# A change to a kernel

A Trainium2 kernel in raw Bass. Each change is traced through the code before it is run; then its result is given, and at the end why.

## The inputs

From the reference program:

~~~python
kernel_name = 'mk_adaln_ffn_d2_seqx_r2_a3fd0e'
~~~

The reference program's inputs, by name, type and shape:

~~~text
x: float32 [32, 128, 2048]
itok_B_3_7: int32 [32]
itok_B_0_7: int32 [32]
itok_B_2182_4065: int32 [32]
_lenS: int32 [32]
L0_cond_A: float32 [8, 2048, 16]
L0_cond_B: float32 [8, 16, 2048]
L0_ffn_up: float32 [16, 128, 512]
L0_ffn_down: float32 [16, 512, 128]
L0_ffn_perm: int32 [2048]
L1_cond_W_sess: float32 [8, 128, 256]
L1_cond_b_sess: float32 [8, 256]
L1_cond_W2: float32 [256, 128]
L1_cond_b2: float32 [128]
L1_ffn_qweight: int32 [2048, 1536]
L1_ffn_weight_scale: float32 [2048, 1]
L1_ffn_weight_zero_point: float32 [2048, 1]
L1_ffn_bias: float32 [2048]
~~~

## The kernel

This version passes the check below. Parts that the changes do not touch are left out, as marked.

~~~python
from contextlib import ExitStack
import numpy as np
import concourse.bass as bass
from concourse import mybir
# ... lines 5 to 10 stand in the diff
P = 128
B, C, D = 32, 128, 2048
NA, R = 8, 16
H, M = 16, 512
NS, HID = 8, 256
NK = D // P
GB = 4
GT = GB * C
NG = B // GB
HQ = 4
NQ = H // HQ
MT = M // P
KG = 7 * R
NIT = NQ * NG
# ... lines 25 to 30 stand in the diff
    if isinstance(i, int) and not 0 <= i2 < LAST:
        return None
# ... lines 33 to 44 stand in the diff
def build(nc, xT, adown, bdown, up, down, w_sess, b_sess, w2, b2, qw, dense, perm, perm_row,
          adapter, session, chan_len, time_len, ident, expand, rows, out):
    with ExitStack() as top:
        def sem(name):
            return top.enter_context(nc.semaphore(name))
        def sb(ctx, name, shape, dt):
            return ctx.enter_context(nc.sbuf_tensor(name, shape, dt))
# ... lines 52 to 58 stand in the diff
        rows_sb = sb(top, "rows_sb", [P, 2], F32)
        perm_sb = sb(top, "perm_sb", [P, NK], I32)
        shift = sb(top, "shift", [P, NK], I32)
        ysum = sb(top, "ysum", [P, STEPS], F32)
        dense_sb = sb(top, "dense_sb", [P, 3, NK], F32)
        nzero = sb(top, "nzero", [P, NK], F32)
        st01 = ExitStack()
        x_idx = sb(st01, "x_idx", [P, NIT, HQ], I32)
# ... lines 67 to 73 stand in the diff
        w2l = sb(st01, "w2l", [P, 2, P], F32R)
        dwt = sb(st01, "dwt", [P, HQ, 2, MT, P], F32R)
        gw = sb(st01, "gw", [P, HQ, NA, M], BF16)
        bxw = sb(st01, "bxw", [P, 2, GT], BF16)
        xt = sb(st01, "xt", [P, 2, HQ, GT], F32)
        psum = top.enter_context(nc.psum_tensor("psum", [P, 8, 512], F32))
        s_small = sem("small_loaded")
        s_tab = sem("tables_ready")
        s_up = sem("up_loaded")
# ... lines 83 to 95 stand in the diff
        s_bsp = sem("bx_split")
        s_bst = sem("bx_stored")
# ... lines 98 to 105 stand in the diff
        s_ph1 = sem("stage0_done")
        st0 = ExitStack()
        up_sb = sb(st0, "up_sb", [P, 2, M], F32)
# ... lines 109 to 130 stand in the diff
        cl_i = sb(st0, "cl_i", [P, B], I32)
        tl_i = sb(st0, "tl_i", [P, B], I32)
        pr_i = sb(st0, "pr_i", [P, D], I32)
        bs_sb = sb(st0, "bs_sb", [P, 2, NS], F32)
        seq = sb(st0, "seq", [P, NS, B], F32)
        pmod = sb(st0, "pmod", [P, NK], I32)
        st0.close()
        st1 = ExitStack()
        xch_ = sb(st1, "x1c_h", [P, 2, GB, HQ * P], F32R)
# ... lines 140 to 152 stand in the diff
        DN, TX, YP, TY = (psum[:, b, :] for b in range(4, 8))
# ... lines 154 to 160 stand in the diff
        s_idx = sem("step_idx_ready")
        s_u = sem("hidden_product")
        s_gl = sem("gelu_done")
        s_gs = sem("gelu_split")
        s_dn = sem("down_product")
        s_x1 = sem("x1_ready")
        s_tx = sem("x1_turned")
# ... lines 168 to 170 left out
        s_gl1 = sem("mixer_gelu")
        s_gh1 = sem("mixer_high")
        s_gs1 = sem("mixer_split")
        s_m2 = sem("y_product")
        s_yb = sem("y_bias_added")
# ... lines 176 to 182 stand in the diff
        yr = sb(st2, "yr", [P, 4, GT], F32)
        yh = sb(st2, "yh", [P, 4, GT], F32R)
        yl = sb(st2, "yl", [P, 4, GT], F32R)
        ones = sb(st2, "ones", [P, P], F32)
# ... lines 187 to 213 left out
        def wait_y_used(eng, g, half, k):
            hh = 2 * g + half
            if k >= 4:
                wait(eng, s_yu, hh * (NK - 1) + k - 3)
            elif not (isinstance(hh, int) and hh == 0):
                if k < 3:
                    eng.wait_ge(s_yu, (hh - 1) * (NK - 1) + k + NK - 3)
# ... lines 221 to 225 left out
        def _(sp):
            for dst, src in ((perm_sb, perm), (ad_i, adapter), (se_i, session), (cl_i, chan_len),
                             (tl_i, time_len), (rows_sb, rows), (ident_sb, ident),
                             (expand_sb, expand), (pr_i, perm_row), (b2_sb, b2)):
                sp.dma_start(dst[:], src[:]).then_inc(s_small, 16)
            sp.dma_start(bs_sb[:].rearrange("p a b -> p (a b)"), b_sess[:]).then_inc(s_small, 16)
            sp.dma_start(dense_sb[:].rearrange("p a b -> p (a b)"), dense[:]).then_inc(s_small, 16)
            sp.dma_start(w2raw[:].rearrange("p a b -> p (a b)"), w2[:]).then_inc(s_small, 16)
# ... lines 234 to 258 stand in the diff
            for q in range(NQ):
                for hq in range(HQ):
                    h = q * HQ + hq
# ... lines 262 to 287 stand in the diff
            def load_half(g, half):
                for k in range(NK):
                    n = k % 4
                    it = g + NG * (k // HQ)
                    it = it if isinstance(it, int) else sp.snap(it)
                    wait(sp, s_ysp, (2 * g + half) * NK + k - 3)
                    sp.dma_start(yr[:, n, :],
                                 y_dram[bass.ds(it, 1), :, k % HQ, :].rearrange("o p t -> (o p) t")).then_inc(s_yld[n], 16)
                    if 6 <= k < 14 and not (isinstance(g, int) and g == 0 and half == 0):
                        load_x1(g, half, k - 6)
            def load_x1(g, half, n):
                row = g * D + (half - 1) * 8 * P + n * P
                row = row if isinstance(row, int) else sp.snap(row)
                if n == 0 and isinstance(g, int):
                    sp.wait_ge(s_qf, NK)
                wait(sp, s_o, (2 * g + half - 1) * 8 + n - 3)
                sp.dma_start(x1r[:, n % 4, :], x1_dram[bass.ds(row, P), :]).then_inc(s_x1l[n % 4], 16)
# ... lines 305 to 311 left out
            for n in range(8):
                sp.wait_ge(s_os[n], 16 * NG * 2)
        @block.gpsimd
        def _(pool):
            pool.wait_ge(s_small, SMALL)
            for k in range(NK):
                nc.gpsimd.indirect_dma_start(
                    arow[:, k, :], None, adown[:],
                    bass.IndirectOffsetOnAxis(ap=perm_sb[:, k:k + 1], axis=0)).then_inc(s_apg, 16)
            pool.wait_ge(s_apg, 16 * NK)
            pool.wait_ge(s_tab, 1)
            def gather_x(it, par, n):
                nc.gpsimd.tensor_copy(sx_idx[:, par, :], x_idx[:, bass.ds(it, 1), :].rearrange("p o h -> p (o h)")).then_inc(s_idx, 1)
                pool.wait_ge(s_idx, n)
                pool.sem_inc(s_seen, 1)
                for hq in range(HQ):
                    nc.gpsimd.indirect_dma_start(
                        xt[:, par, hq, :], None, xT[:],
                        bass.IndirectOffsetOnAxis(ap=sx_idx[:, par, hq:hq + 1], axis=0)).then_inc(s_xld[par], 16)
            def gather_w(it, par, n):
                nc.gpsimd.tensor_copy(sw_idx[:, par, :], w_idx[:, bass.ds(it, 1), :].rearrange("p o h -> p (o h)")).then_inc(s_idx, 1)
                pool.wait_ge(s_idx, n)
                pool.sem_inc(s_seen, 1)
                for b in range(GB):
# ... lines 336 to 372 stand in the diff
            pool.wait_ge(s_ph2, 4)
            for k in range(NK):
                wait(pool, s_qf, k - 1)
                nc.gpsimd.indirect_dma_start(
                    qraw[:, k % 2, :], None, qw[:],
                    bass.IndirectOffsetOnAxis(ap=perm_sb[:, k:k + 1], axis=0)).then_inc(s_q[k % 2], 16)
            with pool.Fori(0, 2 * NG) as hh:
                for n in range(8):
                    row = pool.snap(hh * 8 * P + n * P)
                    pool.wait_ge(s_o, hh * 8 + n + 1)
                    pool.sem_inc(s_seen, 1)
                    pool.dma_start(out[bass.ds(row, P), :], dt_[:, n, :]).then_inc(s_os[n], 16)
# ... lines 385 to 416 stand in the diff
            chosen = [None] * GB
            def hidden(i, k, part):
                u = U[(k + part) % 2]
                for m in range(2):
                    for b in range(GB):
                        col = (2 * part + m) * P
                        g_tile = gw[0:KG, k % HQ, bass.ds(chosen[b], 1), col:col + P].rearrange("p o m -> p (o m)")
# ... lines 424 to 430 stand in the diff
                if now:
                    if k % HQ == 0:
                        for b in range(GB):
                            col = (2 * i + k // HQ) * GB + b
# ... lines 435 to 438 left out
                    wait(pe, s_gl, 2 * s)
                    hidden(i, k, 0)
                if tx:
                    j = UNROLL * tx[0] + tx[1]
                    pe.wait_ge(s_x1, j + 1)
                    wait(pe, s_xl, j)
                    for b in range(GB):
                        mm = nc.tensor.transpose(TX[:, b * C:(b + 1) * C],
                                                 xt[:, tx[1] // HQ, tx[1] % HQ, b * C:(b + 1) * C], ident_sb[:])
                    mm.then_inc(s_tx, 1)
                if now:
# ... lines 450 to 460 stand in the diff
                    for m in range(MT):
                        for w, a in ((0, ah), (1, ah), (0, al)):
                            mm = nc.tensor.matmul(DN, dwt[:, hq, w, m, :], a[:, dn[1] % 2, m // 2, m % 2, :],
                                                  start=(n == 0), stop=(n == 3 * MT - 1))
                            n += 1
                    mm.then_inc(s_dn, 1)
                if ty:
# ... lines 468 to 476 stand in the diff
                    if b == 0:
                        pe.wait_ge(s_wld[par], 16 * GB * (m1[0] + 1))
                        pe.wait_ge(s_xl, v + GB)
                    if now:
                        pe.wait_ge(s_gl, 2 * s + 1)
                    else:
                        pe.wait_ge(s_gl, 2 * STEPS)
                        pe.wait_ge(s_gl1, v - 1)
                    u = U[k % 2]
                    for x in range(2):
                        n = 0
                        for w, a in ((0, xch_), (1, xch_), (0, xcl_)):
                            mm = nc.tensor.matmul(u[:, x, :], ws[:, par, b, w, x * P:(x + 1) * P],
                                                  a[:, par, b, :], start=(n == 0), stop=(n == 2))
                            n += 1
                    mm.then_inc(s_m1, 1)
                if m2:
# ... lines 494 to 503 stand in the diff
            pe.sem_inc(s_m2, CREDIT)
            step_loop(pe, step, 8)
            pe.sem_inc(s_ph2, 1)
            pe.wait_ge(s_ph2, 4)
            for b in range(B):
                pe.wait_ge(s_sd, b + 2)
                bank = b // GB
                mm = nc.tensor.matmul(psum[:, bank, b % GB * C:(b % GB + 1) * C], ones[:], sdiag[:, b % 2, :],
                                      start=True, stop=True)
                mm.then_inc(s_sm, 1)
            def dense_group(g):
                for half in range(2):
                    for k in range(NK):
                        pe.wait_ge(s_qf, k + 1)
                        pe.wait_ge(s_ysp, g * 2 * NK + half * NK + k + 1)
                        for n in range(8):
                            if k == 0:
                                if half == 0 and isinstance(g, int):
                                    pe.wait_ge(s_se, n + 1)
                                else:
                                    pe.wait_ge(s_t, g * NK + half * 8 + n - 7)
# ... lines 525 to 527 left out
                            mm = nc.tensor.matmul(psum[:, n, :], q_sb[:, k, col:col + P], yl[:, k % 4, :],
                                                  start=False, stop=(k == NK - 1))
                            if k == NK - 1:
                                mm.then_inc(s_acc, 1)
                            elif n == 7:
                                mm.then_inc(s_yu, 1)
# ... lines 534 to 537 left out
        def _(act):
            act.wait_ge(s_wsp, 1)
            act.dma_start(ws_dram[0:NS * C, :].rearrange("(s c) h -> c s h", c=C),
                          wsp[:].rearrange("p s x h -> p s (x h)").bitcast(F32)).then_inc(s_wst, 16)
            act.dma_start(ws_dram[NS * C:NS * C + 1, :], zrow[:]).then_inc(s_wst, 16)
            def prepare(g):
# ... lines 544 to 573 stand in the diff
                s = UNROLL * i + k
                wait(act, s_dn, s - 1)
# ... lines 576 to 582 stand in the diff
                if now:
                    act.wait_ge(s_u, 2 * s + 1)
                    gelu(i, k, 0)
                if tx:
                    j = UNROLL * tx[0] + tx[1]
                    act.wait_ge(s_tx, j + 1)
                    if tx[1] % HQ == 0:
                        wait(act, s_m1, j - HQ)
                    dst = xch_[:, tx[1] // HQ, :, tx[1] % HQ * P:(tx[1] % HQ + 1) * P]
                    nc.scalar.activation(dst, TX.rearrange("p (b t) -> p b t", b=GB), ACT.Copy).then_inc(s_xh, 1)
                if now:
                    act.wait_ge(s_u, 2 * s + 2)
                    gelu(i, k, 1)
# ... lines 596 to 603 stand in the diff
                    wait(act, s_gs1, v)
                    b = UNROLL * (m1[0] % (NG // 2)) + m1[1]
                    for x in range(2):
                        a = nc.scalar.activation(raw[:, 2, x, :], U[k % 2][:, x, :], ACT.Gelu,
                                                 bias=bias_v[:, x, bass.ds(b, 1)])
                    a.then_inc(s_gl1, 1)
# ... lines 610 to 627 stand in the diff
                act.wait_ge(s_sm, GB * (bank + 1))
                nc.scalar.activation(sum_sb[:, bank, :], psum[:, bank, :], ACT.Copy).then_inc(s_se, 1)
            def unpack(k):
                act.wait_ge(s_qb, k + 1)
                nc.scalar.activation(q_sb[:, k, :], qraw[:, k % 2, :], ACT.Copy).then_inc(s_qf, 1)
            def y_high(g, half, k):
                act.wait_ge(s_yld[k % 4], 16 * (8 * g + 4 * half + k // 4 + 1))
                wait_y_used(act, g, half, k)
                nc.scalar.activation(yh[:, k % 4, :], yr[:, k % 4, :], ACT.Copy).then_inc(s_yh, 1)
# ... lines 637 to 659 left out
        def _(dve):
# ... lines 661 to 690 left out
            v.tensor_tensor(wsp[:, :, 1, :], wraw[:], wsp[:, :, 0, :].bitcast(F32), ALU.subtract).then_inc(s_wsp, 1)
# ... lines 692 to 701 left out
            v.tensor_copy(seq[:, 0, :], seq[:, 1, :]).then_inc(s_tab, 1)
            dve.wait_ge(s_tab, 1)
            dve.wait_ge(s_apg, 16 * NK)
            base = done
# ... lines 706 to 755 stand in the diff
                    wait(dve, s_ty, v3)
                    b = UNROLL * (ym_item[0] % (NG // 2)) + ym_item[1]
# ... lines 758 to 763 stand in the diff
                    low(k % 2, 0, s_gs)
                if tx:
                    j = UNROLL * tx[0] + tx[1]
                    dve.wait_ge(s_xh, j + 1)
                    cols = slice(tx[1] % HQ * P, (tx[1] % HQ + 1) * P)
                    par = tx[1] // HQ
                    v.tensor_tensor(xcl_[:, par, :, cols], TX.rearrange("p (b t) -> p b t", b=GB),
                                    xch_[:, par, :, cols].bitcast(F32), ALU.subtract).then_inc(s_xl, 1)
# ... lines 772 to 783 stand in the diff
            dve.sem_inc(s_ph2, 1)
            dve.wait_ge(s_ph2, 4)
            v.memset(ones[:], 1.0).then_inc(s_sd, 1)
            n_tot = 0
            ys = ysum[:].rearrange("p (q b) -> p q b", b=B)
            for a, b in ((ys[:, 0, :], ys[:, 1, :]), (ytot[:], ys[:, 2, :]), (ytot[:], ys[:, 3, :])):
                v.tensor_tensor(ytot[:], a, b, ALU.add).then_inc(s_tot, 1)
                n_tot += 1
                dve.wait_ge(s_tot, n_tot)
            for b in range(B):
                wait(dve, s_sm, b - 1)
                v.tensor_scalar(sdiag[:, b % 2, :], ident_sb[:], ytot[:, b:b + 1], None, ALU.mult).then_inc(s_sd, 1)
# ... lines 796 to 799 left out
            def y_low(g, half, k):
                dve.wait_ge(s_yh, (2 * g + half) * NK + k + 1)
                v.tensor_tensor(yl[:, k % 4, :], yr[:, k % 4, :], yh[:, k % 4, :].bitcast(F32),
                                ALU.subtract).then_inc(s_ysp, 1)
            def zero_point(g, half):
                last_g = g - 1 if half == 0 else g
                for n in range(8):
                    nn = 8 * (1 - half) + n
                    dve.wait_ge(s_acc, (2 * g + half - 1) * 8 + n + 1)
                    wait(dve, s_os[n], 16 * (2 * g + half - 1))
# ... lines 810 to 880 left out
~~~

## The check

Each version is built for the chip and then run in the instruction-level simulator with its race detector on. The run must end, and the outputs must be finite and agree with the reference within bounds. A version can fail by a data race, a semaphore race, a deadlock, NaN or inf, wrong values, a read of memory that it has not written, or a refusal by the build. The simulator fills memory that was never written with NaN and refuses most reads of bytes that still belong to an earlier tile. The race detector takes semaphore waits and drains, with what follows from them, as order. Queue order serves between TensorE's matmuls and transposes, except in the row-tile case below; on another engine it does not order a compute instruction's write after an earlier compute instruction's read, whatever the distance. It also counts as data races, when nothing orders them, two engines on one PSUM bank and 32-partition quadrant, reads included; two matmuls from different row tiles of one tiling mode into one bank and quadrant; and two Pool instructions in which different Q7 cores both read or both write the same 16 partitions, the cores being counted from each operand's start partition. A wait on an engine's compute instruction covers its earlier compute instructions. Most reads of SBUF or PSUM bytes last written under another tensor's name are refused, padding included.

## Change 1, to the kernel above

~~~diff
--- before.py
+++ after.py
@@ -5,6 +5,7 @@
 F32 = mybir.dt.float32
 F32R = mybir.dt.float32r
 BF16 = mybir.dt.bfloat16
+F16 = mybir.dt.float16
 I32 = mybir.dt.int32
 ALU = mybir.AluOpType
 ACT = mybir.ActivationFunctionType
@@ -25,6 +26,8 @@
 STEPS = NIT * HQ
 UNROLL = 8
 LAST = STEPS // UNROLL
+AHEAD = 2
+KC = NK // HQ
 CREDIT = 1
 def earlier(i, k, lag):
     i2, k2 = i + (k - lag) // UNROLL, (k - lag) % UNROLL
@@ -33,12 +36,15 @@
     return i2, k2
 def step_loop(engine, body, tail):
     for k in range(UNROLL):
-        body(0, k)
-    with engine.Fori(1, LAST) as i:
+        body(0, k, k // HQ + AHEAD)
+    with engine.Fori(1, (NG - AHEAD) // 2) as i:
         for k in range(UNROLL):
-            body(i, k)
+            body(i, k, 2 * i + (k // HQ + AHEAD))
+    with engine.Fori((NG - AHEAD) // 2, LAST) as i:
+        for k in range(UNROLL):
+            body(i, k, None)
     for k in range(tail):
-        body(LAST, k)
+        body(LAST, k, None)
 def wait(engine, sem, count):
     if not (isinstance(count, int) and count <= 0):
         engine.wait_ge(sem, count)
@@ -52,7 +58,6 @@
         g_dram = nc.dram_tensor("g_parts", [H, 3, R, NA, M], BF16).ap()
         bx_dram = nc.dram_tensor("bx_parts", [NG, P, GT], BF16).ap()
         ws_dram = nc.dram_tensor("ws_parts", [NS * C + 1, 2 * HID], F32).ap()
-        dw_dram = nc.dram_tensor("down_parts", [H, P, 2 * MT * P], F32).ap()
         y_dram = nc.dram_tensor("y_rows", [NIT, P, HQ, GT], F32).ap()
         x1_dram = nc.dram_tensor("x1_rows", [NG * D, GT], F32).ap()
         ident_sb = sb(top, "ident_sb", [P, P], F32)
@@ -67,7 +72,7 @@
         w_idx = sb(st01, "w_idx", [P, NIT, GB], I32)
         ad_v = sb(st01, "ad_v", [P, NIT, GB], I32)
         time_f = sb(st01, "time_f", [P, B], F32)
-        permrow_f = sb(st01, "permrow_f", [P, D], F32)
+        permrow_f = sb(st01, "permrow_f", [P, D], F16)
         bias_v = sb(st01, "bias_v", [P, 2, B], F32)
         b2_sb = sb(st01, "b2_sb", [P, 1], F32)
         w2h = sb(st01, "w2h", [P, 2, P], F32R)
@@ -83,13 +88,15 @@
         s_bld = sem("b_loaded")
         s_apg = sem("a_rows_loaded")
         s_acol = sem("a_tiles_picked")
-        s_xc = [sem(f"x_chunk_loaded{c}") for c in range(4)]
+        s_xc = [sem(f"x_chunk_loaded{c}") for c in range(2)]
         s_xcu = sem("x_chunk_used")
         s_draw = sem("down_loaded")
+        s_dpart = sem("down_part_made")
         s_gmm = sem("g_product")
         s_ghi = sem("g_high")
         s_gsp = sem("g_split")
         s_gst = sem("g_stored")
+        s_bxa = sem("bx_chunk_added")
         s_bxe = sem("bx_copied")
         s_sel = sem("select_ready")
         s_bxs = sem("bx_selected")
@@ -98,8 +105,6 @@
         s_wsp = sem("w_split")
         s_wst = sem("w_stored")
         s_dhi = sem("down_high")
-        s_dsp = sem("down_split")
-        s_dst = sem("down_stored")
         s_dv = sem("vector_step")
         s_bmid = sem("bx_middle")
         s_tot = sem("y_totals")
@@ -109,22 +114,13 @@
         arow = sb(st0, "arow", [P, NK, P], F32)
         acol = sb(st0, "acol", [P, 2, P], F32)
         zrow = sb(st0, "zrow", [1, 2 * HID], F32)
-        bcol = sb(st0, "bcol", [P, NK, P], F32)
-        xch = sb(st0, "xch", [P, 4, 4, GT], F32)
         gpart = sb(st0, "gpart", [P, 3, 2, M], BF16)
         grest = sb(st0, "grest", [P, 2, M], F32)
-        bx_sb = sb(st0, "bx_sb", [P, GT], F32)
-        bxp = sb(st0, "bxp", [P, 3, GT], BF16)
-        bxrest = sb(st0, "bxrest", [P, GT], F32)
-        sel = sb(st0, "sel", [P, GB, P], F32)
-        expand_sb = sb(st0, "expand_sb", [P, P], F32)
-        amask = sb(st0, "amask", [P, B], F32)
         cmask = sb(st0, "cmask", [P, B], F32)
         w_row = sb(st0, "w_row", [P, 2, B], F32)
         wraw = sb(st0, "wraw", [P, NS, HID], F32)
         wsp = sb(st0, "wsp", [P, NS, 2, HID], F32R)
-        draw = sb(st0, "draw", [P, 2, MT * P], F32)
-        dsp = sb(st0, "dsp", [P, 2, 2, MT * P], F32R)
+        draw0 = sb(st0, "draw0", [P, HQ, MT * P], F32)
         w2raw = sb(st0, "w2raw", [P, 2, P], F32)
         ad_i = sb(st0, "ad_i", [P, B], I32)
         se_i = sb(st0, "se_i", [P, B], I32)
@@ -140,13 +136,27 @@
         xcl_ = sb(st1, "x1c_l", [P, 2, GB, HQ * P], F32R)
         ws = sb(st1, "ws", [P, 2, GB, 2, HID], F32R)
         raw = sb(st1, "act_raw", [P, 3, 2, 512], F32)
-        ah = sb(st1, "act_h", [P, 2, 3, 2, 512], F32R)
-        al = sb(st1, "act_l", [P, 2, 3, 2, 512], F32R)
+        ah = sb(st1, "act_h", [P, 2, 2, 2, 512], F32R)
+        al = sb(st1, "act_l", [P, 2, 2, 2, 512], F32R)
+        mh = sb(st1, "mixer_h", [P, 2, 512], F32R)
+        ml = sb(st1, "mixer_l", [P, 2, 512], F32R)
         yb = sb(st1, "y_biased", [P, 512], F32)
         ym = sb(st1, "y_masked", [P, 512], F32)
-        yt = sb(st1, "y_turned", [P, 2, HQ, P], F32)
+        yt = sb(st1, "y_turned", [P, HQ, P], F32)
         sx_idx = sb(st1, "step_x_idx", [P, 2, HQ], I32)
         sw_idx = sb(st1, "step_w_idx", [P, 2, GB], I32)
+        stb = ExitStack()
+        bcol = sb(stb, "bcol", [P, NK, P], F32)
+        xch = sb(stb, "xch", [P, 2, KC // 2, GT], F32)
+        bx_sb = sb(stb, "bx_sb", [P, GT], F32)
+        bxp = sb(stb, "bxp", [P, 3, GT], BF16)
+        sel = sb(stb, "sel", [P, GB, P], F32)
+        expand_sb = sb(stb, "expand_sb", [P, P], F32)
+        amask = sb(stb, "amask", [P, B], F32)
+        stb.close()
+        stc = ExitStack()
+        draw = sb(stc, "draw", [P, HQ, MT * P], F32)
+        stc.close()
         st1.close()
         st01.close()
         U = [psum[:, 0:2, :], psum[:, 2:4, :]]
@@ -154,7 +164,7 @@
         s_gld = [sem(f"g_loaded{n}") for n in range(HQ)]
         s_bld1 = [sem(f"bx_loaded{n}") for n in range(2)]
         s_wld = [sem(f"w_loaded{n}") for n in range(2)]
-        s_dld = [sem(f"down_parts_loaded{n}") for n in range(HQ)]
+        s_dld = sem("down_parts_ready")
         s_xld = [sem(f"x_rows_loaded{n}") for n in range(2)]
         s_x1st = [sem(f"x1_rows_stored{n}") for n in range(2)]
         s_seen = sem("pool_waited")
@@ -176,7 +186,7 @@
         s_ym = sem("y_mask_applied")
         s_ty = sem("y_turned_product")
         s_ye = sem("y_turned_copied")
-        s_yst = [sem(f"y_stored{n}") for n in range(2)]
+        s_yst = sem("y_stored")
         st2 = ExitStack()
         q_sb = sb(st2, "q_sb", [P, NK, D], F32R)
         sum_sb = sb(st2, "sum_sb", [P, NG, GT], F32)
@@ -234,25 +244,34 @@
             sp.dma_start(wraw[:], w_sess[:].rearrange("(s c) h -> c s h", c=C)).then_inc(s_small, 16)
             sp.dma_start(bcol[:], bdown.rearrange("(k p) r -> p k r", p=P)).then_inc(s_bld, 16)
             def load_chunk(g, c):
-                src = xT[bass.ds(g * D + c * 4 * P, 4 * P), :].rearrange("(k p) t -> p k t", p=P)
-                sp.dma_start(xch[:, c, :, :], src).then_inc(s_xc[c], 16)
-            def load_weights(g):
+                for h in range(2):
+                    row = g * D + (c * KC + h * (KC // 2)) * P
+                    row = row if isinstance(row, int) else sp.snap(row)
+                    wait(sp, s_xcu, 2 * (HQ * g + c) + h - 1)
+                    sp.dma_start(xch[:, h, :, :],
+                                 xT[bass.ds(row, KC // 2 * P), :].rearrange("(k p) t -> p k t", p=P)).then_inc(s_xc[h], 16)
+            def load_up(g):
+                g = g if isinstance(g, int) else sp.snap(g)
+                wait(sp, s_gmm, g)
                 sp.dma_start(up_sb[:].rearrange("p h m -> p (h m)"),
                              up[:, bass.ds(g * 2 * M, 2 * M)]).then_inc(s_up, 16)
-                sp.dma_start(draw[:].rearrange("p a m -> p (a m)"),
-                             down[:, bass.ds(g * 2 * MT * P, 2 * MT * P)]).then_inc(s_draw, 16)
-            load_weights(0)
-            for c in range(4):
+            def load_down(q, dst):
+                sp.dma_start(dst[:].rearrange("p a m -> p (a m)"),
+                             down[:, q * HQ * MT * P:(q + 1) * HQ * MT * P]).then_inc(s_draw, 16)
+            load_up(0)
+            load_chunk(0, 0)
+            load_down(0, draw0)
+            for c in range(1, HQ):
                 load_chunk(0, c)
-            with sp.Fori(1, NG) as g:
-                sp.wait_ge(s_gmm, g)
-                sp.wait_ge(s_dsp, g)
-                load_weights(g)
-                for c in range(4):
-                    sp.wait_ge(s_xcu, 4 * g - 3 + c)
-                    load_chunk(g, c)
-            def load_bx(g, par, free):
+            load_up(1)
+            for c in range(HQ):
+                load_chunk(1, c)
+            with sp.Fori(2, H // 2) as g:
+                load_up(g)
+            def load_bx(g, par, free, stored):
                 g = g if isinstance(g, int) else sp.snap(g)
+                free = free if isinstance(free, int) else sp.snap(free)
+                wait(sp, s_bst, stored)
                 wait(sp, s_u, free)
                 sp.dma_start(bxw[:, par, :],
                              bx_dram[bass.ds(g, 1), :, :].rearrange("o p m -> (o p) m")).then_inc(s_bld1[par], 16)
@@ -262,26 +281,31 @@
                     wait(sp, s_u, 2 * (STEPS // NQ * q - HQ + 1 + hq) if q else 0)
                     if h % 2 == 0:
                         sp.wait_ge(s_gst, 48 * (h // 2 + 1))
-                        sp.wait_ge(s_dst, 16 * (h // 2 + 1))
                     for rep in range(4):
                         parts, lo, n = ((0, 2), 2 * R * rep, 2 * R) if rep < 3 else ((2, 3), 6 * R, R)
                         sp.dma_start(gw[lo:lo + n, hq, :, :].rearrange("p a m -> p (a m)"),
                                      g_dram[h, parts[0]:parts[1], :, :, :].rearrange("x r a m -> (x r) (a m)")).then_inc(s_gld[hq], 16)
-                    wait(sp, s_dn, (STEPS // NQ * q - HQ + 1 + hq) if q else 0)
-                    sp.dma_start(dwt[:, hq, :, :, :].rearrange("p x m d -> p (x m d)").bitcast(F32),
-                                 dw_dram[h, :, :]).then_inc(s_dld[hq], 16)
                 def iteration(j, par):
                     it = NG * q + 2 * j + par
                     if not (isinstance(j, int) and it == NIT - 1):
-                        load_bx((2 * j + par + 1) % NG, 1 - par, 2 * HQ * it)
+                        last = isinstance(j, int) and j == NG // 2 - 1 and par == 1
+                        load_bx((2 * j + par + 1) % NG, 1 - par, 2 * HQ * it, 0 if q or last else 64 * (it + 2))
+                    if q == 0 and not (isinstance(j, int) and j == NG // 2 - 1):
+                        for c in range(HQ):
+                            load_chunk(it + AHEAD, c)
                 if q == 0:
-                    sp.wait_ge(s_bst, 64 * NG)
-                    load_bx(0, 0, 0)
+                    load_bx(0, 0, 0, 64)
                 iteration(0, 0)
                 iteration(0, 1)
                 with sp.Fori(1, NG // 2 - 1) as j:
                     iteration(j, 0)
                     iteration(j, 1)
+                if q + 1 < NQ:
+                    if q == 0:
+                        sp.wait_ge(s_bst, 64 * NG)
+                    else:
+                        sp.wait_ge(s_dld, HQ * (q + 1))
+                    load_down(q + 1, draw)
                 iteration(NG // 2 - 1, 0)
                 iteration(NG // 2 - 1, 1)
             sp.wait_ge(s_ph2, 4)
@@ -336,37 +360,56 @@
                     nc.gpsimd.indirect_dma_start(
                         ws[:, par, b, :, :].rearrange("p x h -> p (x h)").bitcast(F32), None, ws_dram[:],
                         bass.IndirectOffsetOnAxis(ap=sw_idx[:, par, b:b + 1], axis=0)).then_inc(s_wld[par], 16)
-            def scatter_x1(it, par):
-                for hq in range(HQ):
-                    pool.wait_ge(s_x1, HQ * it + hq + 1)
-                    pool.sem_inc(s_seen, 1)
-                    nc.gpsimd.indirect_dma_start(
-                        x1_dram[:], bass.IndirectOffsetOnAxis(ap=sx_idx[:, par, hq:hq + 1], axis=0),
-                        xt[:, par, hq, :], None).then_inc(s_x1st[par], 16)
+            def scatter_x1(it, par, hq):
+                pool.wait_ge(s_x1, HQ * it + hq + 1)
+                pool.sem_inc(s_seen, 1)
+                nc.gpsimd.indirect_dma_start(
+                    x1_dram[:], bass.IndirectOffsetOnAxis(ap=sx_idx[:, par, hq:hq + 1], axis=0),
+                    xt[:, par, hq, :], None).then_inc(s_x1st[par], 16)
             pool.sem_inc(s_ph1, 1)
             gather_x(0, 0, 1)
             gather_x(1, 1, 2)
             enter_stage1(pool)
             pool.wait_ge(s_wst, 32)
             gather_w(0, 0, 3)
-            def iteration(it, par, first):
-                scatter_x1(it, par)
+            def down_parts(q, hq):
+                pool.wait_ge(s_draw, 16 * (q + 1))
+                nc.gpsimd.tensor_copy(dwt[:, hq, 0, :, :].rearrange("p m d -> p (m d)"), draw[:, hq, :]).then_inc(s_dpart, 1)
+                pool.wait_ge(s_dpart, (q - 1) * HQ + hq + 1)
+                nc.gpsimd.tensor_tensor(dwt[:, hq, 1, :, :].rearrange("p m d -> p (m d)"), draw[:, hq, :],
+                                        dwt[:, hq, 0, :, :].rearrange("p m d -> p (m d)").bitcast(F32),
+                                        ALU.subtract).then_inc(s_dld, 1)
+            def iteration(it, par, quad):
+                for hq in range(HQ):
+                    scatter_x1(it, par, hq)
+                    if quad is not None and quad + 1 < NQ:
+                        down_parts(quad + 1, hq)
                 if not (isinstance(it, int) and it >= NIT - 2):
                     pool.wait_ge(s_tx, HQ * (it + 1))
-                    pool.wait_ge(s_x1st[par], 16 * HQ * (first + 1))
+                    pool.wait_ge(s_x1st[par], 16 * HQ * ((it - par) // 2 + 1))
                     pool.sem_inc(s_seen, 1)
                     gather_x(it + 2, par, 2 * it + 4)
                 if not (isinstance(it, int) and it == NIT - 1):
                     wait(pool, s_m1, HQ * it)
                     pool.sem_inc(s_seen, 1)
                     gather_w(it + 1, 1 - par, 2 * it + 5 if not (isinstance(it, int) and it >= NIT - 2) else 2 * NIT)
-            iteration(0, 0, 0)
-            iteration(1, 1, 0)
-            with pool.Fori(1, NIT // 2 - 1) as j:
-                iteration(2 * j, 0, j)
-                iteration(2 * j + 1, 1, j)
-            iteration(NIT - 2, 0, 0)
-            iteration(NIT - 1, 1, 0)
+            def store_bx(g):
+                pool.wait_ge(s_bsp, g + 1)
+                pool.sem_inc(s_seen, 1)
+                for lo, part in ((0, 0), (32, 1), (64, 2), (96, 0)):
+                    pool.dma_start(bx_dram[bass.ds(g, 1), lo:lo + 32, :].rearrange("o p t -> (o p) t"),
+                                   bxp[lo:lo + 32, part, :]).then_inc(s_bst, 16)
+            for q in range(NQ):
+                def pair(j):
+                    for par in range(2):
+                        it = NG * q + 2 * j + par
+                        iteration(it, par, q if isinstance(j, int) and j == NG // 2 - 1 and par == 1 else None)
+                        if q == 0 and not (isinstance(j, int) and j == NG // 2 - 1):
+                            store_bx(it + AHEAD)
+                pair(0)
+                with pool.Fori(1, NG // 2 - 1) as j:
+                    pair(j)
+                pair(NG // 2 - 1)
             for par in range(2):
                 pool.wait_ge(s_x1st[par], 16 * HQ * NIT // 2)
             pool.sem_inc(s_ph2, 1)
@@ -385,32 +428,40 @@
         @block.tensor
         def _(pe):
             pe.wait_ge(s_bld, 16)
-            def adapter_rows(g):
+            def weights(g):
                 pe.wait_ge(s_up, 16 * g + 16)
                 pe.wait_ge(s_acol, g + 1)
                 wait(pe, s_gsp, g)
                 for n in range(2):
                     mm = nc.tensor.matmul(psum[:, n, :], acol[:, n, :], up_sb[:, n, :], start=True, stop=True)
                 mm.then_inc(s_gmm, 1)
-                wait(pe, s_bxe, g)
-                for k in range(NK):
-                    if k % 4 == 0:
-                        pe.wait_ge(s_xc[k // 4], 16 * g + 16)
-                    mm = nc.tensor.matmul(psum[:, 2, :], bcol[:, k, :], xch[:, k // 4, k % 4, :],
-                                          start=(k == 0), stop=(k == NK - 1))
-                    if k % 4 == 3:
+            def bx_chunk(g, c):
+                n = HQ * g + c
+                wait(pe, s_bxa, n)
+                for k in range(KC):
+                    h = k // (KC // 2)
+                    if k % (KC // 2) == 0:
+                        pe.wait_ge(s_xc[h], 16 * (n + 1))
+                    mm = nc.tensor.matmul(TY, bcol[:, c * KC + k, :], xch[:, h, k % (KC // 2), :],
+                                          start=(k == 0), stop=(k == KC - 1))
+                    if k % (KC // 2) == KC // 2 - 1:
                         mm.then_inc(s_xcu, 1)
-                pe.wait_ge(s_bxe, g + 1)
+            def bx_select(g):
+                pe.wait_ge(s_bxa, HQ * (g + 1))
                 pe.wait_ge(s_sel, g + 1)
-                wait(pe, s_bsp, g)
                 for b in range(GB):
-                    mm = nc.tensor.matmul(psum[:, 3, b * C:(b + 1) * C], sel[:, b, :],
+                    mm = nc.tensor.matmul(YP[:, b * C:(b + 1) * C], sel[:, b, :],
                                           bx_sb[:, b * C:(b + 1) * C], start=True, stop=True)
                 mm.then_inc(s_bxs, 1)
-            adapter_rows(0)
-            with pe.Fori(1, NG) as g:
-                adapter_rows(g)
-            pe.wait_ge(s_bsp, NG)
+            for g in range(AHEAD):
+                weights(g)
+                for c in range(HQ):
+                    bx_chunk(g, c)
+                bx_select(g)
+                pe.wait_ge(s_bxe, g + 1)
+            with pe.Fori(AHEAD, H // 2) as g:
+                weights(g)
+            pe.wait_ge(s_gsp, H // 2)
             pe.sem_inc(s_ph1, 1)
             enter_stage1(pe)
             adapters = ad_v[0:1, :, :].rearrange("p i b -> p (i b)")
@@ -424,7 +475,7 @@
                         mm = nc.tensor.matmul(u[:, m, b * C:(b + 1) * C], g_tile,
                                               bxw[0:KG, k // HQ, b * C:(b + 1) * C], start=True, stop=True)
                 mm.then_inc(s_u, 1)
-            def step(i, k):
+            def step(i, k, group):
                 s = UNROLL * i + k
                 now, dn, tx = earlier(i, k, 0), earlier(i, k, 1), earlier(i, k, 2)
                 m1, m2, ty = earlier(i, k, 6), earlier(i, k, 7), earlier(i, k, 8)
@@ -450,11 +501,15 @@
                     if earlier(i, k, 7):
                         pe.wait_ge(s_gl1, s - 6)
                     hidden(i, k, 1)
+                if group is not None:
+                    if ty:
+                        wait(pe, s_ye, UNROLL * ty[0] + ty[1] + CREDIT)
+                    bx_chunk(group, k % HQ)
                 if dn:
                     j = UNROLL * dn[0] + dn[1]
                     par, hq = dn[1] // HQ, dn[1] % HQ
                     if par == 0:
-                        pe.wait_ge(s_dld[hq], 16 * (dn[0] // (NG // 2) + 1))
+                        pe.wait_ge(s_dld, dn[0] // (NG // 2) * HQ + (hq + 1))
                     pe.wait_ge(s_gs, 2 * j + 2)
                     wait(pe, s_x1, j)
                     n = 0
@@ -468,9 +523,15 @@
                     v = UNROLL * ty[0] + ty[1]
                     pe.wait_ge(s_ym, v + 1)
                     wait(pe, s_ye, v + CREDIT)
+                    if group is not None:
+                        pe.wait_ge(s_bxa, HQ * group + k % HQ + 1)
                     for t in range(HQ):
                         mm = nc.tensor.transpose(TY[:, t * P:(t + 1) * P], ym[:, t * P:(t + 1) * P], ident_sb[:])
                     mm.then_inc(s_ty, 1)
+                if group is not None and k % HQ == HQ - 1:
+                    if m2:
+                        wait(pe, s_yb, UNROLL * m2[0] + m2[1])
+                    bx_select(group)
                 if m1:
                     v = UNROLL * m1[0] + m1[1]
                     par, b = m1[1] // GB, m1[1] % GB
@@ -494,10 +555,12 @@
                     v = UNROLL * m2[0] + m2[1]
                     pe.wait_ge(s_gs1, v + 1)
                     wait(pe, s_yb, v)
+                    if group is not None and k % HQ == HQ - 1:
+                        pe.wait_ge(s_bxe, group + 1)
                     n = 0
                     for x in range(2):
-                        for w, a in ((w2h, ah), (w2l, ah), (w2h, al)):
-                            mm = nc.tensor.matmul(YP, w[:, x, :], a[:, m2[1] % 2, 2, x, :],
+                        for w, a in ((w2h, mh), (w2l, mh), (w2h, ml)):
+                            mm = nc.tensor.matmul(YP, w[:, x, :], a[:, x, :],
                                                   start=(n == 0), stop=(n == 5))
                             n += 1
                     mm.then_inc(s_m2, 1)
@@ -544,30 +607,27 @@
                 act.wait_ge(s_gmm, g + 1)
                 wait(act, s_gst, 48 * g)
                 nc.scalar.activation(gpart[:, 0, :, :], psum[:, 0:2, :], ACT.Copy).then_inc(s_ghi, 1)
-                act.wait_ge(s_draw, 16 * g + 16)
-                wait(act, s_dst, 16 * g)
-                nc.scalar.activation(dsp[:, :, 0, :], draw[:], ACT.Copy).then_inc(s_dhi, 1)
                 act.wait_ge(s_gsp, g + 1)
                 for part in range(3):
                     act.dma_start(g_dram[bass.ds(2 * g, 2), part, :, :, :].rearrange("h r a m -> (r a) h m"),
                                   gpart[:, part, :, :]).then_inc(s_gst, 16)
-                act.wait_ge(s_dsp, g + 1)
-                act.dma_start(dw_dram[bass.ds(2 * g, 2), :, :].rearrange("h p x -> p h x"),
-                              dsp[:].rearrange("p h x m -> p h (x m)").bitcast(F32)).then_inc(s_dst, 16)
-                act.wait_ge(s_xcu, 4 * g + 4)
-                wait(act, s_bxs, g)
-                nc.scalar.activation(bx_sb[:], psum[:, 2, :], ACT.Copy).then_inc(s_bxe, 1)
+            def bx_copy(g):
+                act.wait_ge(s_bxs, g + 1)
+                nc.scalar.activation(bx_sb[:], YP, ACT.Copy).then_inc(s_bxe, 1)
+            for g in range(AHEAD):
+                prepare(g)
+                if g == 0:
+                    act.wait_ge(s_draw, 16)
+                    nc.scalar.activation(dwt[:, :, 0, :, :].rearrange("p h m d -> p h (m d)"), draw0[:],
+                                         ACT.Copy).then_inc(s_dhi, 1)
+                bx_copy(g)
                 act.wait_ge(s_bsp, g + 1)
                 for lo, part in ((0, 0), (32, 1), (64, 2), (96, 0)):
-                    act.dma_start(bx_dram[bass.ds(g, 1), lo:lo + 32, :].rearrange("o p t -> (o p) t"),
-                                  bxp[lo:lo + 32, part, :]).then_inc(s_bst, 16)
-            prepare(0)
-            with act.Fori(1, NG) as g:
+                    act.dma_start(bx_dram[g, lo:lo + 32, :], bxp[lo:lo + 32, part, :]).then_inc(s_bst, 16)
+            with act.Fori(AHEAD, H // 2) as g:
                 prepare(g)
             act.wait_ge(s_wst, 32)
-            act.wait_ge(s_gst, 48 * NG)
-            act.wait_ge(s_bst, 64 * NG)
-            act.wait_ge(s_dst, 16 * NG)
+            act.wait_ge(s_gst, 48 * (H // 2))
             act.sem_inc(s_ph1, 1)
             enter_stage1(act)
             def gelu(i, k, part):
@@ -576,7 +636,7 @@
                 nc.scalar.activation(ah[:, k % 2, part, :, :], U[(k + part) % 2], ACT.Gelu)
                 wait(act, s_gs, 2 * s - 1 + part)
                 nc.scalar.activation(raw[:, part, :, :], U[(k + part) % 2], ACT.Gelu).then_inc(s_gl, 1)
-            def step(i, k):
+            def step(i, k, group):
                 s = UNROLL * i + k
                 now, tx = earlier(i, k, 0), earlier(i, k, 2)
                 m1, m2, ty = earlier(i, k, 6), earlier(i, k, 7), earlier(i, k, 8)
@@ -596,8 +656,10 @@
                 if ty:
                     v = UNROLL * ty[0] + ty[1]
                     act.wait_ge(s_ty, v + 1)
-                    wait(act, s_yst[k % 2], 8 * (v - ty[1] % 2) + CREDIT)
-                    nc.scalar.activation(yt[:, k % 2, :, :].rearrange("p a b -> p (a b)"), TY, ACT.Copy).then_inc(s_ye, 1)
+                    wait(act, s_yst, 16 * v + CREDIT)
+                    nc.scalar.activation(yt[:].rearrange("p a b -> p (a b)"), TY, ACT.Copy).then_inc(s_ye, 1)
+                if group is not None and k % HQ == HQ - 1:
+                    bx_copy(group)
                 if m1:
                     v = UNROLL * m1[0] + m1[1]
                     act.wait_ge(s_m1, v + 1)
@@ -610,18 +672,16 @@
                 if ty:
                     act.wait_ge(s_ye, UNROLL * ty[0] + ty[1] + 1 + CREDIT)
                     y_dst = y_dram[bass.ds(2 * ty[0] + ty[1] // GB, 1), :, :, ty[1] % GB * C:(ty[1] % GB + 1) * C]
-                    act.dma_start(y_dst.rearrange("o p k t -> (o p) k t"), yt[:, k % 2, :, :]).then_inc(s_yst[k % 2], 16)
+                    act.dma_start(y_dst.rearrange("o p k t -> (o p) k t"), yt[:]).then_inc(s_yst, 16)
                 if m2:
                     v = UNROLL * m2[0] + m2[1]
                     act.wait_ge(s_m2, v + 1 + CREDIT)
                     wait(act, s_ym, v)
                     nc.scalar.activation(yb[:], YP, ACT.Identity, bias=b2_sb[:, 0:1]).then_inc(s_yb, 1)
             act.sem_inc(s_ye, CREDIT)
-            for n in range(2):
-                act.sem_inc(s_yst[n], CREDIT)
+            act.sem_inc(s_yst, CREDIT)
             step_loop(act, step, 8)
-            for n in range(2):
-                act.wait_ge(s_yst[n], 8 * STEPS + CREDIT)
+            act.wait_ge(s_yst, 16 * STEPS + CREDIT)
             act.sem_inc(s_ph2, 1)
             act.wait_ge(s_ph2, 4)
             for bank in range(NG):
@@ -706,50 +766,61 @@
             def prepare(g):
                 wait(dve, s_gmm, g)
                 v.tensor_copy(acol[:], arow[:, bass.ds(2 * g, 2), :]).then_inc(s_acol, 1)
-                wait(dve, s_bxs, g)
-                for b in range(GB):
-                    a = v.tensor_scalar(sel[:, b, :], expand_sb[:], amask[:, bass.ds(g * GB + b, 1)], None, ALU.mult)
-                a.then_inc(s_sel, 1)
                 dve.wait_ge(s_ghi, g + 1)
                 v.tensor_tensor(grest[:], psum[:, 0:2, :], gpart[:, 0, :, :], ALU.subtract).then_inc(s_dv, 1)
-                dve.wait_ge(s_dv, 4 * g + (base + 1))
+                dve.wait_ge(s_dv, 2 * g + (base + 1))
                 v.tensor_copy(gpart[:, 1, :, :], grest[:]).then_inc(s_dv, 1)
-                dve.wait_ge(s_dv, 4 * g + (base + 2))
+                dve.wait_ge(s_dv, 2 * g + (base + 2))
                 v.tensor_tensor(gpart[:, 2, :, :], grest[:], gpart[:, 1, :, :], ALU.subtract).then_inc(s_gsp, 1)
                 dve.wait_ge(s_gsp, g + 1)
-                dve.wait_ge(s_dhi, g + 1)
-                v.tensor_tensor(dsp[:, :, 1, :], draw[:], dsp[:, :, 0, :].bitcast(F32), ALU.subtract).then_inc(s_dsp, 1)
-                dve.wait_ge(s_bxs, g + 1)
+            def bx_add(g, c):
+                n = HQ * g + c
+                if c == 0:
+                    wait(dve, s_bxs, g)
+                    for b in range(GB):
+                        a = v.tensor_scalar(sel[:, b, :], expand_sb[:], amask[:, bass.ds(g * GB + b, 1)], None, ALU.mult)
+                    a.then_inc(s_sel, 1)
+                    wait(dve, s_bsp, g)
+                    dve.wait_ge(s_xcu, 2 * n + 2)
+                    v.tensor_copy(bx_sb[:], TY).then_inc(s_bxa, 1)
+                else:
+                    dve.wait_ge(s_bxa, n)
+                    dve.wait_ge(s_xcu, 2 * n + 2)
+                    v.tensor_tensor(bx_sb[:], bx_sb[:], TY, ALU.add).then_inc(s_bxa, 1)
+            def bx_parts(g):
+                dve.wait_ge(s_bxe, g + 1)
                 wait(dve, s_bst, 64 * g)
-                v.tensor_copy(bxp[:, 0, :], psum[:, 3, :]).then_inc(s_dv, 1)
-                dve.wait_ge(s_dv, 4 * g + (base + 3))
-                v.tensor_tensor(bxrest[:], psum[:, 3, :], bxp[:, 0, :], ALU.subtract).then_inc(s_dv, 1)
-                dve.wait_ge(s_dv, 4 * g + (base + 4))
-                v.tensor_copy(bxp[:, 1, :], bxrest[:]).then_inc(s_bmid, 1)
-                dve.wait_ge(s_bmid, g + 1)
-                v.tensor_tensor(bxp[:, 2, :], bxrest[:], bxp[:, 1, :], ALU.subtract).then_inc(s_bsp, 1)
-                dve.wait_ge(s_bsp, g + 1)
-            prepare(0)
-            with dve.Fori(1, NG) as g:
+                v.tensor_copy(bxp[:, 0, :], bx_sb[:]).then_inc(s_bmid, 1)
+                dve.wait_ge(s_bmid, 3 * g + 1)
+                v.tensor_tensor(bx_sb[:], bx_sb[:], bxp[:, 0, :], ALU.subtract).then_inc(s_bmid, 1)
+                dve.wait_ge(s_bmid, 3 * g + 2)
+                v.tensor_copy(bxp[:, 1, :], bx_sb[:]).then_inc(s_bmid, 1)
+                dve.wait_ge(s_bmid, 3 * g + 3)
+                v.tensor_tensor(bxp[:, 2, :], bx_sb[:], bxp[:, 1, :], ALU.subtract).then_inc(s_bsp, 1)
+            for g in range(AHEAD):
+                prepare(g)
+                for c in range(HQ):
+                    bx_add(g, c)
+                    if g == 0 and c == 0:
+                        dve.wait_ge(s_dhi, 1)
+                        v.tensor_tensor(dwt[:, :, 1, :, :].rearrange("p h m d -> p h (m d)"), draw0[:],
+                                        dwt[:, :, 0, :, :].rearrange("p h m d -> p h (m d)").bitcast(F32),
+                                        ALU.subtract).then_inc(s_dld, 1)
+                        dve.sem_inc(s_dld, HQ - 1)
+                bx_parts(g)
+            with dve.Fori(AHEAD, H // 2) as g:
                 prepare(g)
             dve.wait_ge(s_wsp, 1)
-            dve.wait_ge(s_dsp, NG)
+            dve.wait_ge(s_dld, HQ)
             dve.sem_inc(s_ph1, 1)
             enter_stage1(dve)
             def low(par, slot, done_sem):
                 v.tensor_tensor(al[:, par, slot, :, :], raw[:, slot, :, :],
                                 ah[:, par, slot, :, :].bitcast(F32), ALU.subtract).then_inc(done_sem, 1)
-            def step(i, k):
+            def step(i, k, group):
                 s = UNROLL * i + k
                 now, dn, tx = earlier(i, k, 0), earlier(i, k, 1), earlier(i, k, 2)
                 m2, ym_item = earlier(i, k, 7), earlier(i, k, 8)
-                if m2:
-                    v2 = UNROLL * m2[0] + m2[1]
-                    dve.wait_ge(s_gl1, v2 + 1)
-                    wait(dve, s_m2, v2 - 1 + CREDIT)
-                    v.tensor_copy(ah[:, m2[1] % 2, 2, :, :], raw[:, 2, :, :]).then_inc(s_gh1, 1)
-                    dve.wait_ge(s_gh1, v2 + 1)
-                    low(m2[1] % 2, 2, s_gs1)
                 if ym_item:
                     v3 = UNROLL * ym_item[0] + ym_item[1]
                     dve.wait_ge(s_yb, v3 + 1)
@@ -758,6 +829,13 @@
                     v.scalar_tensor_tensor(ym[:], permrow_f[:, bass.ds(ym_item[0] // (NG // 2) * HQ * P, HQ * P)],
                                            time_f[:, bass.ds(b, 1)], yb[:], ALU.is_lt, ALU.mult,
                                            accum_out=ysum[:, bass.ds(v3, 1)]).then_inc(s_ym, 1)
+                if m2:
+                    v2 = UNROLL * m2[0] + m2[1]
+                    dve.wait_ge(s_gl1, v2 + 1)
+                    wait(dve, s_m2, v2 + CREDIT)
+                    v.tensor_copy(mh[:], raw[:, 2, :, :]).then_inc(s_gh1, 1)
+                    dve.wait_ge(s_gh1, v2 + 1)
+                    v.tensor_tensor(ml[:], raw[:, 2, :, :], mh[:].bitcast(F32), ALU.subtract).then_inc(s_gs1, 1)
                 if now:
                     dve.wait_ge(s_gl, 2 * s + 1)
                     wait(dve, s_dn, s - 1)
@@ -772,12 +850,16 @@
                 if now:
                     dve.wait_ge(s_gl, 2 * s + 2)
                     low(k % 2, 1, s_gs)
+                if group is not None:
+                    bx_add(group, k % HQ)
                 if dn:
                     j = UNROLL * dn[0] + dn[1]
                     par, hq = dn[1] // HQ, dn[1] % HQ
                     dve.wait_ge(s_dn, j + 1)
                     dve.wait_ge(s_xld[par], 16 * HQ * (dn[0] + 1))
                     v.tensor_tensor(xt[:, par, hq, :], xt[:, par, hq, :], DN, ALU.add).then_inc(s_x1, 1)
+                if group is not None and k % HQ == HQ - 1:
+                    bx_parts(group)
             step_loop(dve, step, 8)
             for watched, count in ((s_x1, STEPS), (s_ym, STEPS), (s_xl, STEPS), (s_gs1, STEPS)):
                 dve.wait_ge(watched, count)
~~~

### Trace

**Step 1. The hunks in order.**
- Constants: `F16`, `AHEAD = 2`, `KC = 4`. `step_loop` passes a third argument, the bx group, or `None`.
- DRAM `dw_dram` is gone. `permrow_f` becomes F16.
- Semaphores: `s_xc` has two entries. `s_dpart` and `s_bxa` are new. `s_dsp` and `s_dst` are gone.
- SBUF: the bx buffers move to `stb` above st1. `draw` in `stc` overlays `stb`. `draw0` is in st0. `mh` and `ml` replace slot 2 of `ah` and `al`, and `yt` has one slot.
- `s_dld` and `s_yst` become single semaphores.
- SP: half-chunk loads, `load_up`, `load_down`, `load_bx` with `stored`, and chunk loads inside `iteration`.
- Pool: `down_parts` and `store_bx`, with loops nested by quad.
- PE: `weights`, `bx_chunk` (TY, bank 7) and `bx_select` (YP, bank 6), also called inside steps.
- ACT: `bx_copy`, stores for groups 0 and 1, and the `yt` waits.
- DVE: `bx_add`, `bx_parts`, the first `dwt` split, and a reordered step.

**Step 2. The group schedule.** STEPS = 128 and LAST = 16. `body(0, k, k // HQ + AHEAD)` gives group 2 for steps 0-3 and group 3 for steps 4-7. `Fori(1, 3)` gives groups 4, 5 at i=1 and 6, 7 at i=2. `Fori(3, 16)` passes `None`. With 0 and 1 from stage 0, each group occurs once.

**Step 3. Does SBUF still fit?** In bytes per partition:
- top: 512+8+64+64+512+192+64 = 1416.
- st01: 1536+128+4096+256+4+2048+16384+32768+2048+16384 = 75652.
- st1: five buffers of 16384 = 81920, plus `raw` 12288, `mh`/`ml` 8192, `yb`/`ym`/`yt` 6144, indices 64 = 108608.
- stb: 8192+8192+2048+3072+2048+512+128 = 24192.

The sum is 209868. The Trainium skill's SBUF page gives about 208 KiB usable, so about 3,000 bytes remain, enough for small padding.

**Step 4. Do early writes to `stb` hit live st0 bytes?** st0 is 4096+8192+1024+2048+6144+4096+128+256+8192+16384+8192+1024+512+8192+64+1024+64 = 69632. `stb` begins 108608 above the same base, and `sx_idx`, written by `gather_x` before `enter_stage1`, begins at 108544. Both lie above st0. `draw` covers exactly `bcol` and is loaded for q=0 only after `sp.wait_ge(s_bst, 64 * NG)`.

**Step 5. Stage 0, group 0.** The half-chunk load waits `s_xcu >= 2n+h-1`. For n=1, h=0 that is 1, the first half of chunk 0 used; for h=1 it is 2. Each `s_xc[h]` therefore has one DMA in flight, and PE waits 16(n+1). `bx_add` waits `s_xcu` 2n+2 and then reads TY; PE waits `s_bxa` n before writing it again. `bx_select` waits `s_bxa` 4 and `s_sel` 1. ACT waits `s_bxs` 1 before it overwrites `bx_sb`, and DVE waits `s_bxe` 1. The in-place subtraction is fenced by `s_bmid` 1, 2 and 3. No cycle here.

**Step 6. `dwt` and `s_dld`.** ACT writes the high half from `draw0`, DVE waits `s_dhi` 1, writes the low half and raises `s_dld` to 4. DVE waits 4 before `s_ph1`. Later quads add one per `hq`, and PE asks for 4·quad+hq+1. The counts agree.

**Step 7. Operands.** `permrow_f` holds permutation values up to 2047, exact in fp16. Pool's `down_parts` touches SBUF only. The bf16 `bxp` input and the fp32 `bx_sb` are ordinary DVE operands.

**Step 8. SP entering stage 1, q=0.** `load_bx(0, 0, 0, 64)` passes once group 0 is stored; ACT's group 1 store follows DVE's wait for that same 64. `iteration(0, 0)`, it=0, calls `load_bx(1, 1, 0, 128)`. ACT stored groups 0 and 1, so it passes. Then `load_chunk(2, c)` runs for four c. PE steps 0-3 consume those chunks, n = 8..11, leaving each `s_xc[h]` at 192.

**Step 9. SP it=1.** The call is `load_bx(2, 0, 8, 64 * 3)`. Its first wait is `wait(sp, s_bst, stored)`, with stored = 192. Only afterwards come `load_chunk(it + AHEAD, c)`, the loads of group 3. Who brings `s_bst` from 128 to 192? ACT's bx stores are under `for g in range(AHEAD)`, so only 0 and 1. Group 2 is stored by Pool's `store_bx(it + AHEAD)` with it=0, which is called after `iteration(0, 0, None)` returns.

**Step 10. What Pool's iteration 0 needs.** `scatter_x1` waits `s_x1 >= hq + 1`, thus 4 for hq=3. `gather_x` follows behind `pool.wait_ge(s_tx, 4)`. Down item 3 has lag 1, so its matmuls and `s_dn` = 4 come in PE step 4. DVE adds it and raises `s_x1` to 4 only after `dve.wait_ge(s_dn, j + 1)`. Transpose item 3 has lag 2, so `s_tx` = 4 comes in PE step 5.

**Step 11. PE step 4 (i=0, k=4, group 3).** In code order: hidden part 0, transpose of item 2 (`s_tx` = 3), hidden part 1, then `bx_chunk(group, k % HQ)`, and after that `if dn:`. `bx_chunk(3, 0)` has n=12 and executes `pe.wait_ge(s_xc[0], 208)`. The semaphore stands at 192. The missing load is issued only in SP's iteration it=1, behind the wait of step 9.

**Step 12. Can any side leave the ring?** PE waits for SP's chunk load in front of the down product. SP waits for `s_bst` 192. Pool issues that store only after `s_x1` 4 and `s_tx` 4. DVE cannot raise `s_x1` to 4 without `s_dn` 4, which is PE's next block. `s_xcu` is not what holds SP: for n=12 it asks for 23, and 24 will be reached. Nor does the `s_u` term matter: 8 is met after PE step 3. Could chunks of group 3 be loaded elsewhere? The stage 0 calls cover groups 0 and 1, and it=0 covers 2; no other call exists. Engine streams issue in program order, so no timing helps. The ring closes on every schedule.

**Step 13. Remaining places.** `mh` is rewritten after `s_m2` reaches v2+CREDIT, i.e. v2 products done, which matches one slot. `yt` is rewritten after `s_yst` 16v+CREDIT, one slot again. For YP in step 3 there is no m2, and PE already waited `s_bxe` 2, so bank 6 is free. Steps 0-3 show no earlier race. `enter_stage1` is left out of the print, and nothing in the ring depends on it.

**Step 14. Weighing.** The space sum fits, and the stage 0 handshakes and new overlays are ordered. The certain fault is the ring PE step 4 → SP it=1 → Pool `store_bx(2)` → PE steps 4 and 5. The forecast is that the run will stop there, before any output is written.

Verdict before the run: it deadlocks (chance of passing: 4 in 100).

### Result

The version deadlocked.

~~~text
DeadlockException: Deadlock detected!
simulate(): machine quiescent with 22 timeline(s) still parked — deadlock:
  Core 0: PL waits for DVE, DVE waits for PE, PE waits for SP, SP waits for PL.
  The program has branches, so an instruction said to be still to come may never run.
  Core 0: PL is stuck at I-1171 (EventSemaphore, just before kernel.py:366): x1_ready (Sem147) is 3 and must be >= 4. DVE I-10864 (TensorTensor, kernel.py:860) would add 1, but comes 2 instructions after I-10861, where DVE is stuck; 20 more instructions would add to it.
  Core 0: DVE is stuck at I-10861 (TensorCopy, kernel.py:785): x_chunk_used (Sem108) is 24 and must be >= 26. PE I-3823 (Matmult, kernel.py:445) would add 1, but comes 1 instruction after I-3822, where PE is stuck; 23 more instructions would add to it.
  Core 0: PE is stuck at I-3822 (Matmult, kernel.py:445): x_chunk_loaded0 (Sem106) is 192 and must be >= 208. SP I-158 (DMACopy, kernel.py:251) would add 16, but comes 2 instructions after I-155, where SP is stuck; 11 more instruction
~~~

## Trying a fix

Steps 9 to 12 found it: `x_chunk_loaded0` 192 of 208 stops PE in `bx_chunk`, `x_chunk_used` 24 of 26 stops DVE, `x1_ready` 3 of 4 stops PL. SP must issue `load_chunk` before `load_bx`, whose `stored` wait needs Pool's progress. The message is cut.

~~~diff
--- before.py
+++ after.py
@@ -288,10 +288,10 @@
                 def iteration(j, par):
                     it = NG * q + 2 * j + par
+                    if q == 0 and not (isinstance(j, int) and j == NG // 2 - 1):
+                        for c in range(HQ):
+                            load_chunk(it + AHEAD, c)
                     if not (isinstance(j, int) and it == NIT - 1):
                         last = isinstance(j, int) and j == NG // 2 - 1 and par == 1
                         load_bx((2 * j + par + 1) % NG, 1 - par, 2 * HQ * it, 0 if q or last else 64 * (it + 2))
-                    if q == 0 and not (isinstance(j, int) and j == NG // 2 - 1):
-                        for c in range(HQ):
-                            load_chunk(it + AHEAD, c)
                 if q == 0:
                     load_bx(0, 0, 0, 64)
~~~

For iteration `it`, the last chunk load needs only PE step 4·it+2; `load_bx(it + 1)` then serves step 4·it+4, and Pool's store of that group follows step 4·it+1. The ring opens for every group, with counts and space unchanged. What remains at risk is code the stopped run never reached: the YP handovers from step 7 on, the TY handovers from step 8 on, and Pool's `down_parts`, whose waits recount correctly. A pass is likely. Chance of passing: 80 in 100.

The patched version stopped with an error in the simulator.

~~~text
RuntimeError: Attempt to update semaphore #120 bx_stored in software dma but it must start at 0 and instead its value is 128
~~~

### A second try, on top of the first

The first fault is gone: Pool's first `store_bx`, for group 2, comes after `s_x1` 4 and `s_tx` 4, so PE passed `bx_chunk(3, 0)`. A second fault that it hid now shows. The message says that `bx_stored` holds 128 where a software DMA needs it to start at 0. The change made `s_bst` shared: ACT stores groups 0 and 1, two groups of four DMAs of 16, thus 128, and then Pool's `pool.dma_start` increments the same semaphore. The repair can let one issuer own `s_bst`. Pool can store groups 0 and 1 too, before `s_ph1`, which leaves every count on `s_bst` as it is; a second semaphore would need every wait split. The other semaphores of Pool's printed DMAs show no other incrementer.

~~~diff
--- before.py
+++ after.py
@@ -367,4 +367,12 @@
                     x1_dram[:], bass.IndirectOffsetOnAxis(ap=sx_idx[:, par, hq:hq + 1], axis=0),
                     xt[:, par, hq, :], None).then_inc(s_x1st[par], 16)
+            def store_bx(g):
+                pool.wait_ge(s_bsp, g + 1)
+                pool.sem_inc(s_seen, 1)
+                for lo, part in ((0, 0), (32, 1), (64, 2), (96, 0)):
+                    pool.dma_start(bx_dram[bass.ds(g, 1), lo:lo + 32, :].rearrange("o p t -> (o p) t"),
+                                   bxp[lo:lo + 32, part, :]).then_inc(s_bst, 16)
+            for g in range(AHEAD):
+                store_bx(g)
             pool.sem_inc(s_ph1, 1)
             gather_x(0, 0, 1)
@@ -394,10 +402,4 @@
                     pool.sem_inc(s_seen, 1)
                     gather_w(it + 1, 1 - par, 2 * it + 5 if not (isinstance(it, int) and it >= NIT - 2) else 2 * NIT)
-            def store_bx(g):
-                pool.wait_ge(s_bsp, g + 1)
-                pool.sem_inc(s_seen, 1)
-                for lo, part in ((0, 0), (32, 1), (64, 2), (96, 0)):
-                    pool.dma_start(bx_dram[bass.ds(g, 1), lo:lo + 32, :].rearrange("o p t -> (o p) t"),
-                                   bxp[lo:lo + 32, part, :]).then_inc(s_bst, 16)
             for q in range(NQ):
                 def pair(j):
@@ -622,7 +624,4 @@
                                          ACT.Copy).then_inc(s_dhi, 1)
                 bx_copy(g)
-                act.wait_ge(s_bsp, g + 1)
-                for lo, part in ((0, 0), (32, 1), (64, 2), (96, 0)):
-                    act.dma_start(bx_dram[g, lo:lo + 32, :], bxp[lo:lo + 32, part, :]).then_inc(s_bst, 16)
             with act.Fori(AHEAD, H // 2) as g:
                 prepare(g)
~~~

With Pool as sole issuer, `s_bst` is 0 at its first software DMA and reaches 64 per group as before. No ring arises: in stage 0 DVE's `bx_parts(1)` waits for 64, and Pool's store of group 0 needs only `s_bsp` 1. `gather_x` and Pool's `s_ph1` now come after `s_bsp` 2, which DVE reaches without them. The later steps, the TY and YP handovers and `down_parts` are still unrun, so a third fault remains possible. Chance of passing: 77 in 100.

The patched version passed the check.

The pass confirms that both faults are cured; the patched version was not run on a chip. Moving all four chunk loads ahead adds more order than needed, and Pool's early `gather_x` now stands behind `s_bsp` 2, which it does not need. Two statements are too strong. "SP must issue `load_chunk` before `load_bx`" holds for chunk 0 from `it` = 1 on, and for chunk 1 from `it` = 2 on, where the wait of `gather_w` on `s_m1` also counts. "Every wait split" is false: `load_bx(0, 0, 0, 64)` counts ACT's stores alone.

## Why change 1 failed

The deciding rule comes from the code: an increment that stands behind a wait in its own stream cannot serve what that wait depends on. Before the change, SP loaded every chunk in stage 0 and only then ran `sp.wait_ge(s_bst, 64 * NG)`, so no chunk load stood behind a store that needs PE's steps. A chip would hang in the ring too.

The second fault has another rule. The Trainium skill's DMA page asks that a DMA's semaphore be dedicated and be 0 at its first use by a DMA, and the simulator enforces the start value for software DMAs. Earlier, ACT's hardware DMAs alone raised `s_bst`. The change handed the later stores to Pool, whose DMAs are software ones, and kept the semaphore. The ring hid this, because it stopped Pool before its first `store_bx`.

The trace in hindsight. The verdict was right, and steps 9 to 12 decided it. The space sum of step 3 recounts to 209868 bytes, and the failing version did build. Step 13 noted that `enter_stage1` is left out; the engines were stuck past it.

The trace noted in step 9 that ACT and Pool both raise `s_bst`, but did not ask whether a software DMA may take over a semaphore that is no longer 0. The first try's run answered that. The shared counts are ordered, since Pool's store of group 2 follows DVE's wait for 128; the start value was the fault. The patched version also ran the later steps and `down_parts`, which the ring had kept from running.

To carry over. When setup work moves into a pipelined loop across several engines, take each new wait, find the instruction that raises it, and list every wait that stands before that instruction on its own engine. Check especially whether a prefetch placed after such a wait feeds work that the wait itself depends on. When a DMA moves to another engine, check also who else raises its semaphore, and what it holds at the first software DMA.
